# A change to a kernel

A Trainium2 kernel in raw Bass. Each change is traced through the code before it is run; then its result is given, and at the end why.

## The inputs

From the reference program:

~~~python
kernel_name = 'mk_adj_preln_d2_adj_r2_24ec30'
~~~

The reference program's inputs, by name, type and shape:

~~~text
x: float32 [8192, 64]
adj: float32 [8192, 8192]
L0_gnn_t: float32 [1]
L0_gnn_B: float32 [64, 64]
L0_gnn_W1: float32 [65, 128]
L0_gnn_b1: float32 [128]
L0_gnn_W2: float32 [128, 64]
L0_gnn_b2: float32 [64]
L1_gnn_W: float32 [64, 64]
L1_gnn_att_self: float32 [8, 8]
L1_gnn_att_neigh: float32 [8, 8]
L1_gnn_bias: float32 [8, 8]
~~~

## The kernel

This version passes the check below. Parts that the changes do not touch are left out, as marked.

~~~python
from contextlib import ExitStack
import concourse.bass as bass
from concourse import mybir
F32 = mybir.dt.float32
I32 = mybir.dt.int32
U32 = mybir.dt.uint32
ALU = mybir.AluOpType
ACT = mybir.ActivationFunctionType
AX = mybir.AxisListType
P = 128
N = 8192
D = 64
HID = 128
HEADS, HD = 8, 8
NB = N // P
W = 512
S = N // W
TB = W // P
CB = 8
NC = NB // CB
RING = 4
HALF = CB * W // 2
QUAD = 32
FA = D + 2 * HEADS
EPS = 1e-5
SLOPE = 0.2
MASK = 1e10
LEAD = 505.0
HALF_SCORE = 50.0
OG = 8
QG = NB // OG
def build(nc, x, adj, adj_t, w1, w1_t, b1, t_in, w2, b2, b_t, w_gat, w_gat_t, att_self, att_neigh, bias, out):
    with ExitStack() as ctx:
        def sb(name, shape, dt=F32):
            return ctx.enter_context(nc.sbuf_tensor(name, shape, dt))
        def pb(name, shape, dt=F32):
            return ctx.enter_context(nc.psum_tensor(name, shape, dt))
        def sem(name):
            return ctx.enter_context(nc.semaphore(name))
        feats_dram = nc.dram_tensor("feats_dram", (N, D), F32, kind="Internal").ap()
        neigh_dram = nc.dram_tensor("neigh_dram", (HEADS, N), F32, kind="Internal").ap()
        ring = sb("ring", [P, RING * CB * W])
        xb = sb("xb", [P, NB, D])
        ones_cols = sb("ones_cols", [P, QUAD])
        h_t = sb("h_t", [P, N])
        x_pb = sb("x_pb", [P, NB, D])
        x_tq = sb("x_tq", [P, NB, D])
        feats = sb("feats", [P, NB * FA])
        max_lo = sb("max_lo", [P, HALF])
        max_hi = sb("max_hi", [P, HALF])
        cand = sb("cand", [P, TB, NB])
        hidden = sb("hidden", [HID, W])
        acc_sb = sb("acc_sb", [P, W])
        row_sb = sb("row_sb", [P, W])
# ... lines 55 to 59 left out
        h_strip = sb("h_strip", [D, W])
        stat = sb("stat", [P, 4, TB])
        rstd = sb("rstd", [P, TB])
        squares = [acc_sb, row_sb]
        pstat = sb("pstat", [P, 5, NB])
        ident = sb("ident", [P, P])
        b_t_sb = sb("b_t_sb", [D, D])
        w1_sb = sb("w1_sb", [D, HID])
        w2_sb = sb("w2_sb", [HID, D])
        hid_bias = sb("hid_bias", [HID, 4])
        out_bias = sb("out_bias", [P, 1])
        fold_halves = sb("fold_halves", [P, D])
        fold_rows = sb("fold_rows", [P, 1])
        w_ext = sb("w_ext", [D, FA])
        w_gat_t_sb = sb("w_gat_t_sb", [D, D])
        att_diag = sb("att_diag", [D, 2 * HEADS])
        att_col = sb("att_col", [D, 2])
        head_mask = sb("head_mask", [D, HEADS])
# ... lines 78 to 87 left out
        first = sb("first", [P, NB])
        second = sb("second", [P, NB])
        best = sb("best", [P, NB], U32)
        score_max = sb("score_max", [P, S])
        gap = sb("gap", [P, 4, NB])
        good = sb("good", [P, 4])
        flag = sb("flag", [1, 1], I32)
        gathered = x_pb
        acc = [pb(f"acc{i}", [P, W]) for i in range(2)]
        row_sums = pb("row_sums", [P, W])
        ps_hid = pb("ps_hid", [P, W])
        ps_acc_bank = pb("ps_acc_bank", [P, W])
        ps_acc = ps_acc_bank[:, 0:TB * (D + 1)].rearrange("q (t f) -> q t f", f=D + 1)
        ps_xb = pb("ps_xb", [P, TB, D])
        ps_turn = pb("ps_turn", [P, W])
        ps_feat = pb("ps_feat", [P, TB, FA])
        consts_in = sem("consts_in")
        att_in = sem("att_in")
        b_t_in = sem("b_t_in")
        x_in = [sem(f"x_in{k}") for k in range(2)]
        x_tq_in = sem("x_tq_in")
        w_in = sem("w_in")
        pool_const = sem("pool_const")
        dve_const = sem("dve_const")
        w_ext_ready = sem("w_ext_ready")
# ... lines 113 to 117 left out
        pro_recip = sem("pro_recip")
        pro_std = sem("pro_std")
        pro_norm = sem("pro_norm")
        pro_turned = sem("pro_turned")
        pro_h = sem("pro_h")
        pro_xb = sem("pro_xb")
        xb_done = sem("xb_done")
        chunk_in = [sem(f"chunk_in{r}") for r in range(RING)]
        pe_chunk = sem("pe_chunk")
        lo_done = sem("lo_done")
        hi_done = sem("hi_done")
        fold = sem("fold")
        hid_ready = sem("hid_ready")
        hid_done = sem("hid_done")
        strip_h_done = sem("strip_h_done")
        acc_ready = sem("acc_ready")
        acc_copied = sem("acc_copied")
        rows_copied = sem("rows_copied")
        acc_turned = sem("acc_turned")
        acc_tq_done = sem("acc_tq_done")
        chain = sem("chain")
        x1_done = sem("x1_done")
# ... lines 140 to 191 left out
        h_by_block = h_t[0:D, :].rearrange("d (p b) -> d b p", b=NB)
        feats_v = feats[:, :].rearrange("q (t f) -> q t f", f=FA)
        pro_banks = [ps_turn[0:D, :].rearrange("d (k q) -> d k q", q=P),
                     ps_acc_bank[0:D, :].rearrange("d (k q) -> d k q", q=P)]
        def slot(n):
            return ring[:, (n % RING) * CB * W:(n % RING + 1) * CB * W]
        def wide(a, k, n=D):
            return a.unsqueeze(2).to_broadcast([P, k, n])
        block = ctx.enter_context(nc.Block())
        @block.sync
        def _(sp):
            for k, (b0, b1_) in enumerate(((0, 2 * CB), (2 * CB, NB))):
                sp.dma_start(x_pb[:, b0:b1_, :], x_by_p[:, b0:b1_, :]).then_inc(x_in[k], 16)
                if k == 0:
                    sp.dma_start(b_t_sb[:, :], b_t).then_inc(b_t_in, 16)
            for n in range(RING):
                sp.dma_start(slot(n), adj_t[n]).then_inc(chunk_in[n % RING], 16)
            sp.dma_start(x_tq[:, :, :], x_by_q).then_inc(x_tq_in, 16)
            def load(s, c):
                sp.wait_ge(pe_chunk, s * NC + (c - RING + 1))
                sp.wait_ge(hi_done, s * NC + (c - RING + 1))
                sp.sem_inc(sp_past, 1)
                src = adj_t[bass.ds(s * NC + c, 1)].rearrange("a p f -> (a p) f")
                sp.dma_start(slot(c), src).then_inc(chunk_in[c % RING], 16)
            def store_feats(s):
                sp.wait_ge(feat_done, s + 1)
                sp.sem_inc(sp_past, 1)
                sp.dma_start(feats_by_q[:, bass.ds(s * TB, TB), :],
                             feats_v[:, bass.ds(s * TB, TB), 0:D]).then_inc(feat_stored, 16)
            for c in range(RING, NC):
                load(0, c)
            with sp.Fori(1, S) as s:
                for c in range(NC):
                    load(s, c)
                store_feats(s - 1)
            store_feats(S - 1)
            for g in range(QG):
                sp.wait_ge(out_done, g + 1)
                ts = slice(g * OG, (g + 1) * OG)
                sp.dma_start(out_by_q[:, ts, :], gathered[:, ts, :]).then_inc(stored, 16)
            sp.wait_ge(stored, 16 * QG)
            sp.wait_ge(flag_done, 1)
            general = sp.value_load(flag[0:1, 0:1], min_val=0, max_val=1)
            with sp.If(general != 0):
                sp.wait_ge(gen_copied, NB // 4)
                sp.dma_start(neigh_dram, h_t[0:HEADS, :]).then_inc(gen_neigh_stored, 16)
                sp.wait_ge(gen_neigh_stored, 16)
                with sp.Fori(0, NB) as ib:
                    sp.wait_ge(gen_head, ib * HEADS + 1)
                    sp.sem_inc(sp_past, 1)
                    rows = adj.rearrange("(t q) j -> t q j", q=P)[bass.ds(ib, 1)]
                    sp.dma_start(ring[:, 0:N], rows.rearrange("a q j -> (a q) j")).then_inc(gen_row_in, 16)
                    with sp.Fori(0, HEADS) as h:
                        sp.wait_ge(gen_head, ib * HEADS + h + 1)
                        sp.sem_inc(sp_past, 1)
                        sp.dma_start(ring[:, N:2 * N], neigh_dram[bass.ds(h, 1), :].to_broadcast([P, N]))\
                            .then_inc(gen_neigh_in, 16)
                    sp.wait_ge(gen_out, ib + 1)
                    sp.sem_inc(sp_past, 1)
                    dst = out.rearrange("(t q) d -> t q d", q=P)[bass.ds(ib, 1)]
                    sp.dma_start(dst.rearrange("a q d -> (a q) d"), tmp[:, 0, :]).then_inc(gen_stored, 16)
                    sp.wait_ge(gen_stored, ib * 16 + 16)
                    sp.sem_inc(sp_past, 1)
        @block.gpsimd
        def _(pool):
            for n, (dst, value) in enumerate(((ones[:, :], 1.0), (eps[:, :], EPS), (ones_cols[:, :], 1.0),
                                              (out_bias[D:P, :], 0.0),
                                              (head_mask[:, :], 1.0), (ident[:, :], 0.0))):
                pool.memset(dst, value).then_inc(pool_const, 1)
                pool.wait_ge(pool_const, n + 1)
            pool.affine_select(out=ident[:, :], in_=ident[:, :], compare_op=ALU.not_equal, fill=1.0,
                               base=0, pattern=[[-1, P]], channel_multiplier=1).then_inc(pool_const, 1)
            pool.wait_ge(pool_const, 7)
            pool.affine_select(out=head_mask[:, :], in_=head_mask[:, :], compare_op=ALU.is_ge, fill=0.0,
                               base=0, pattern=[[-HD, HEADS]], channel_multiplier=1).then_inc(pool_const, 1)
            pool.wait_ge(pool_const, 8)
            pool.affine_select(out=head_mask[:, :], in_=head_mask[:, :], compare_op=ALU.is_ge, fill=0.0,
                               base=HD - 1, pattern=[[HD, HEADS]], channel_multiplier=-1)\
                .then_inc(pool_const, 1)
            pool.wait_ge(pool_const, 9)
            pool.iota(row_base[:, :], pattern=[[P * P, NB]], base=0, channel_multiplier=P)\
                .then_inc(pool_const, 1)
            for g in range(NC):
                b = slice(g * CB, (g + 1) * CB)
                pool.wait_ge(pro_recip, g + 1)
                pool.tensor_tensor(x_pb[:, b, :], x_pb[:, b, :], wide(pstat[:, 4, b], CB), ALU.mult)\
                    .then_inc(pro_norm, 1)
            with pool.Fori(0, S) as s:
                pool.wait_ge(cls_row_done, s + 1)
                pool.sem_inc(pool_past, 1)
                for k in range(TB):
                    pool.indirect_dma_start(
                        out=cand[:, k, :], out_offset=None, in_=classes,
                        in_offset=bass.IndirectOffsetOnAxis(ap=cls_row[:, k:k + 1], axis=0),
                    ).then_inc(cand_in, 16)
            pool.wait_ge(feat_stored, 16 * S)
            pool.wait_ge(best_done, S - 1)
            for t in range(NB):
                if t == NB - TB:
                    pool.wait_ge(best_done, S)
                pool.indirect_dma_start(
                    out=gathered[:, t, :], out_offset=None, in_=feats_dram,
                    in_offset=bass.IndirectOffsetOnAxis(ap=best[:, t:t + 1], axis=0),
                ).then_inc(got[t // OG], 16)
        @block.scalar
        def _(act):
            act.wait_ge(pool_const, 10)
            def load_weights():
                for dst, src in ((w_gat_t_sb[:, :], w_gat_t), (w1_sb[:, :], w1), (w2_sb[:, :], w2),
                                 (hid_bias[:, 0:1], b1), (hid_bias[:, 1:2], w1_t),
                                 (hid_bias[:, 2:3], t_in.to_broadcast([HID, 1])), (out_bias[0:D, :], b2),
                                 (w_ext[:, 0:D], w_gat), (bias_row[:, :], bias.to_broadcast([P, D]))):
                    act.dma_start(dst, src).then_inc(consts_in, 16)
                act.dma_start(att_col[:, 0:1], att_self).then_inc(att_in, 16)
                act.dma_start(att_col[:, 1:2], att_neigh).then_inc(att_in, 16)
            def square(g):
                act.wait_ge(pro_centred, g + 1)
                if g >= 2:
                    act.wait_ge(pro_var, g - 1)
                act.activation(squares[g % 2][:, :], x_pb[:, g * CB:(g + 1) * CB, :].rearrange("p b d -> p (b d)"),
                               ACT.Square).then_inc(pro_squared, 1)
            def deviation(g):
                act.wait_ge(pro_var, g + 1)
                act.activation(pstat[:, 3, g * CB:(g + 1) * CB], pstat[:, 2, g * CB:(g + 1) * CB], ACT.Sqrt,
                               bias=eps[:, :], scale=1.0 / D).then_inc(pro_std, 1)
            def place(g):
                act.wait_ge(pro_turned, g + 1)
                for half, src in enumerate(pro_banks):
                    b = g * CB + half * 4
                    act.activation(h_by_block[:, b:b + 4, :], src, ACT.Relu).then_inc(pro_h, 1)
                act.wait_ge(pro_xb, g + 1)
                act.copy(xb[:, g * CB:(g + 1) * CB, :],
                         ps_hid[:, :].rearrange("p (b d) -> p b d", d=D)).then_inc(xb_done, 1)
            for g in range(NC + 2):
                if g < NC:
                    square(g)
                if g == 0:
                    load_weights()
                if 1 <= g <= NC:
                    deviation(g - 1)
                if g >= 2:
                    place(g - 2)
            act.wait_ge(w_ext_ready, 1)
            act.copy(w_ext[:, D:FA], ps_feat[0:D, 0, 0:2 * HEADS]).then_inc(w_ext_done, 1)
            def tanh(s):
                act.wait_ge(hid_ready, s + 1)
                act.activation(hidden[:, :], ps_hid[:, :], ACT.Tanh, bias=hid_bias[:, 3:4])\
                    .then_inc(hid_done, 1)
            def strip_h(s):
                act.copy(h_strip[:, :], h_t[0:D, bass.ds(s * W, W)]).then_inc(strip_h_done, 1)
            def finish_strip(s, parity, last=False):
                act.wait_ge(acc_ready, s + 1)
                act.activation(acc_sb[:, :], acc[parity][:, :], ACT.Identity, bias=out_bias[:, :])\
                    .then_inc(acc_copied, 1)
                act.copy(row_sb[:, :], row_sums[:, :]).then_inc(rows_copied, 1)
                act.wait_ge(acc_turned, s + 1)
                act.copy(acc_tq[:, :, :], ps_acc[:, :, :]).then_inc(acc_tq_done, 1)
                if not last:
                    strip_h(s + 1)
                act.wait_ge(var_done, s + 1)
                act.activation(stat[:, 3, :], stat[:, 2, :], ACT.Sqrt, bias=eps[:, :], scale=1.0 / D)\
                    .then_inc(std_done, 1)
                act.wait_ge(h1_turned, s + 1)
                act.activation(h1_t[:, :], (ps_hid if last else ps_turn)[0:D, :], ACT.Relu).then_inc(h1_t_done, 1)
                act.wait_ge(feat_ready, s + 1)
                act.copy(feats[:, bass.ds(s * (TB * FA), TB * FA)],
                         ps_feat[:, :, :].rearrange("q t f -> q (t f)")).then_inc(feat_done, 1)
            strip_h(0)
            act.wait_ge(dve_const, 6)
            tanh(0)
            with act.Fori(0, S // 2 - 1) as r:
                for k in range(2):
                    finish_strip(2 * r + k, k)
                    tanh(2 * r + k + 1)
            finish_strip(S - 2, 0)
# ... lines 367 to 372 left out
                    act.wait_ge(gen_max, n + 1)
                    act.activation(h_t[:, :], h_t[:, :], ACT.Exp, bias=gap[:, 1, 0:1], accum_out=gap[:, 2, 0:1])\
                        .then_inc(gen_exp, 1)
        @block.vector
        def _(dve):
            def constants():
                dve.wait_ge(consts_in, 144)
                dve.wait_ge(att_in, 32)
                dve.wait_ge(pool_const, 10)
                for k in range(2):
                    dve.tensor_scalar(att_diag[:, k * HEADS:(k + 1) * HEADS], head_mask[:, :], att_col[:, k:k + 1],
                                      None, ALU.mult).then_inc(dve_const, 1)
                dve.tensor_tensor(hid_bias[:, 3:4], hid_bias[:, 1:2], hid_bias[:, 2:3], ALU.mult)\
                    .then_inc(dve_const, 1)
                dve.wait_ge(dve_const, 3)
                dve.tensor_tensor(hid_bias[:, 3:4], hid_bias[:, 3:4], hid_bias[:, 0:1], ALU.add)\
                    .then_inc(dve_const, 1)
                dve.tensor_tensor(fold_halves[:, :], ident[:, 0:D], ident[:, D:P], ALU.add).then_inc(dve_const, 1)
                dve.tensor_reduce(fold_rows[:, :], ident[:, :].rearrange("p (a b) -> p b a", b=QUAD)[:, 0, :], AX.X, ALU.add)\
                    .then_inc(dve_const, 1)
            def centre(g):
                b = slice(g * CB, (g + 1) * CB)
                dve.wait_ge(x_in[g >= 2], 16)
                dve.tensor_reduce(pstat[:, 0, b], x_pb[:, b, :], AX.X, ALU.add).then_inc(pro_chain, 1)
                dve.wait_ge(pro_chain, 2 * g + 1)
                dve.tensor_scalar(pstat[:, 1, b], pstat[:, 0, b], -1.0 / D, None, ALU.mult).then_inc(pro_chain, 1)
                dve.wait_ge(pro_chain, 2 * g + 2)
                dve.tensor_tensor(x_pb[:, b, :], x_pb[:, b, :], wide(pstat[:, 1, b], CB), ALU.add)\
                    .then_inc(pro_centred, 1)
            def variance(g):
                b = slice(g * CB, (g + 1) * CB)
                dve.wait_ge(pro_squared, g + 1)
                dve.tensor_reduce(pstat[:, 2, b], squares[g % 2][:, :].rearrange("p (b d) -> p b d", d=D),
                                  AX.X, ALU.add).then_inc(pro_var, 1)
            def reciprocal(g):
                b = slice(g * CB, (g + 1) * CB)
                dve.wait_ge(pro_std, g + 1)
                dve.reciprocal(pstat[:, 4, b], pstat[:, 3, b]).then_inc(pro_recip, 1)
            def fold_chunk(s, c):
                n = s * NC + c
                dve.wait_ge(chunk_in[c % RING], s * (16 * NC // RING) + 16 * (c // RING + 1))
                lo, hi = slot(c)[:, 0:HALF], slot(c)[:, HALF:2 * HALF]
                if c == 0:
                    dve.tensor_tensor(max_lo[:, :], lo, hi, ALU.max).then_inc(hi_done, 1)
                elif c == 1:
                    dve.tensor_tensor(max_hi[:, :], lo, hi, ALU.max).then_inc(hi_done, 1)
                else:
                    dve.wait_ge(hi_done, n)
                    dve.tensor_tensor(max_lo[:, :], max_lo[:, :], lo, ALU.max).then_inc(lo_done, 1)
                    dve.tensor_tensor(max_hi[:, :], max_hi[:, :], hi, ALU.max).then_inc(hi_done, 1)
            def fold_maxima(s):
                dve.wait_ge(hi_done, s * NC + NC)
                dve.wait_ge(lo_done, s * (NC - 2) + NC - 2)
                dve.tensor_tensor(max_lo[:, :], max_lo[:, :], max_hi[:, :], ALU.max).then_inc(fold, 1)
                dve.wait_ge(fold, s * 2 + 1)
                dve.tensor_tensor(max_lo[:, 0:2 * W], max_lo[:, 0:2 * W], max_lo[:, 2 * W:4 * W], ALU.max)\
                    .then_inc(fold, 1)
                dve.wait_ge(fold, s * 2 + 2)
                dve.tensor_tensor(runmax[:, :], max_lo[:, 0:W], max_lo[:, W:2 * W], ALU.max)\
                    .then_inc(runmax_done, 1)
# ... lines 433 to 462 left out
            def residual(s):
                x1 = x_tq[:, bass.ds(s * TB, TB), :]
                c0 = s * 6
                dve.wait_ge(acc_tq_done, s + 1)
                dve.tensor_tensor(tmp[:, :, :], ps_xb[:, :, :],
                                  acc_tq[:, :, D:D + 1].to_broadcast([P, TB, D]), ALU.mult).then_inc(chain, 1)
                dve.wait_ge(chain, c0 + 1)
                dve.tensor_tensor(tmp[:, :, :], acc_tq[:, :, 0:D], tmp[:, :, :], ALU.subtract).then_inc(chain, 1)
                dve.wait_ge(chain, c0 + 2)
                dve.tensor_tensor(x1, x1, tmp[:, :, :], ALU.add).then_inc(x1_done, 1)
                dve.wait_ge(x1_done, s + 1)
                dve.sem_inc(dve_past, 1)
                dve.tensor_reduce(stat[:, 0, :], x1, AX.X, ALU.add).then_inc(chain, 1)
                dve.wait_ge(chain, c0 + 3)
                dve.tensor_scalar(stat[:, 1, :], stat[:, 0, :], -1.0 / D, None, ALU.mult).then_inc(chain, 1)
                dve.wait_ge(chain, c0 + 4)
                dve.tensor_tensor(cen[:, :, :], x1, wide(stat[:, 1, :], TB), ALU.add).then_inc(chain, 1)
                dve.wait_ge(chain, c0 + 5)
                dve.tensor_tensor(tmp[:, :, :], cen[:, :, :], cen[:, :, :], ALU.mult).then_inc(chain, 1)
                dve.wait_ge(chain, c0 + 6)
                dve.tensor_reduce(stat[:, 2, :], tmp[:, :, :], AX.X, ALU.add).then_inc(var_done, 1)
            def scale_h1(s):
                dve.wait_ge(std_done, s + 1)
                dve.reciprocal(rstd[:, :], stat[:, 3, :]).then_inc(h1_done, 1)
                dve.wait_ge(h1_done, 2 * s + 1)
                dve.tensor_tensor(h1[:, :, :], cen[:, :, :], wide(rstd[:, :], TB), ALU.mult).then_inc(h1_done, 1)
            def score_bound(s):
                dve.wait_ge(feat_done, s + 1)
                dve.sem_inc(dve_past, 1)
                dve.tensor_reduce(score_max[:, bass.ds(s, 1)], feats_v[:, bass.ds(s * TB, TB), D:FA], AX.XY,
                                  ALU.max, apply_absolute_value=True).then_inc(score_done, 1)
            def strip(s):
                dve.wait_ge(runmax_done, s)
                for c in range(NC):
                    fold_chunk(s, c)
                    if c == 3:
                        search_classes(s - 1)
                        residual(s - 1)
                    if c == 4:
                        scale_h1(s - 1)
                    if c == 6:
                        search_candidates(s - 1)
                dve.wait_ge(runmax_turned, s)
                fold_maxima(s)
                score_bound(s - 1)
            for g in range(NC + 2):
                if g < NC:
                    centre(g)
                if 1 <= g <= NC:
                    variance(g - 1)
                if g >= 2:
                    reciprocal(g - 2)
                if g >= 3:
                    fold_chunk(0, g - 3)
            constants()
            fold_chunk(0, NC - 1)
            fold_maxima(0)
            dve.wait_ge(x_tq_in, 16)
            with dve.Fori(1, S) as s:
                strip(s)
            residual(S - 1)
            scale_h1(S - 1)
            search_classes(S - 1)
            search_candidates(S - 1)
            score_bound(S - 1)
            dve.wait_ge(top_kept, 2 * S)
            dve.tensor_scalar(gap[:, 1, :], first[:, :], -1.0, MASK, ALU.add, ALU.mult).then_inc(end_chain, 1)
            dve.tensor_scalar(gap[:, 2, :], second[:, :], -1.0, MASK, ALU.add, ALU.mult).then_inc(end_chain, 1)
            dve.wait_ge(end_chain, 2)
            dve.tensor_tensor(gap[:, 3, :], gap[:, 1, :], gap[:, 2, :], ALU.subtract).then_inc(end_chain, 1)
            dve.wait_ge(end_chain, 3)
            dve.tensor_reduce(good[:, 0:1], gap[:, 3, :], AX.X, ALU.min).then_inc(end_chain, 1)
            dve.wait_ge(score_done, S)
            dve.tensor_reduce(good[:, 1:2], score_max[:, :], AX.X, ALU.max).then_inc(end_chain, 1)
            dve.wait_ge(end_chain, 5)
            dve.tensor_scalar(good[:, 2:3], good[:, 0:1], LEAD, None, ALU.is_ge).then_inc(end_chain, 1)
# ... lines 539 to 541 left out
            dve.wait_ge(good_count, 1)
            dve.tensor_scalar(flag[:, :], ps_hid[0:1, 0:1], P - 0.5, None, ALU.is_lt).then_inc(flag_done, 1)
            for g in range(QG):
                ts = slice(g * OG, (g + 1) * OG)
# ... lines 546 to 555 left out
            with dve.If(general != 0):
# ... lines 557 to 563 left out
                with dve.Fori(0, NB) as ib:
                    dve.wait_ge(gen_row_in, ib * 16 + 16)
                    dve.tensor_scalar(row, row, -1.0, MASK, ALU.add, ALU.mult).then_inc(gen_mask, 1)
                    with dve.Fori(0, HEADS) as h:
# ... lines 568 to 586 left out
                        dve.wait_ge(gen_exp, n + 1)
                        dve.reciprocal(gap[:, 3, 1:2], gap[:, 2, 0:1]).then_inc(gen_chain, 1)
                        dve.wait_ge(gen_chain, c0 + 6)
                        dve.wait_ge(gen_sum, n + 1)
                        dve.tensor_scalar(cen[:, 0:1, :].rearrange("q a d -> q (a d)")[:, bass.ds(h * HD, HD)],
                                          ps_hid[:, 0:HD], gap[:, 3, 1:2], None, ALU.mult).then_inc(gen_chain, 1)
                        dve.wait_ge(gen_chain, c0 + 7)
                        dve.sem_inc(gen_head, 1)
                    dve.tensor_tensor(h1[:, 0, :], cen[:, 0, :], bias_row[:, :], ALU.add).then_inc(gen_mask, 1)
                    dve.wait_ge(gen_mask, ib * 2 + 2)
                    dve.scalar_tensor_tensor(tmp[:, 0, :], h1[:, 0, :], 0.0,
                                             x_tq[:, bass.ds(ib, 1), :].rearrange("q a d -> q (a d)"),
                                             ALU.max, ALU.add).then_inc(gen_out, 1)
        @block.tensor
        def _(pe):
            def turn_first(g):
                pe.wait_ge(pro_norm, g + 1)
                if g:
                    pe.wait_ge(pro_h, 2 * g)
                for k in range(CB):
                    last = pe.transpose(pro_banks[k // 4][:, k % 4, :], x_pb[:, g * CB + k, :], ident[:, :])
                last.then_inc(pro_turned, 1)
            def first_xb(g):
                pe.wait_ge(pro_h, 2 * g + 2)
                if g:
                    pe.wait_ge(xb_done, g)
                for k in range(CB):
                    last = pe.matmul(ps_hid[:, k * D:(k + 1) * D], h_by_block[:, g * CB + k, :], b_t_sb[:, :],
                                     start=True, stop=True)
                last.then_inc(pro_xb, 1)
            def products(s, c, parity):
                pe.wait_ge(chunk_in[c % RING], s * (16 * NC // RING) + 16 * (c // RING + 1))
                for b in range(CB):
                    at = (b % 2) * D
                    pe.matmul(acc[parity][at:at + D, :], xb[:, c * CB + b, :], slot(c)[:, b * W:(b + 1) * W],
                              start=(c == 0 and b < 2), stop=(c == NC - 1 and b == CB - 1))
            def sums(c):
                for b in range(CB):
                    at = (b % 4) * QUAD
                    last = pe.matmul(row_sums[at:at + QUAD, :], ones_cols[:, :], slot(c)[:, b * W:(b + 1) * W],
                                     start=(c == 0 and b < 4), stop=(c == NC - 1 and b >= CB - 4))
                last.then_inc(pe_chunk, 1)
            def mlp_hidden(s):
                pe.wait_ge(strip_h_done, s + 1)
                pe.matmul(ps_hid[:, :], w1_sb[:, :], h_strip[:, :], start=True, stop=True).then_inc(hid_ready, 1)
            def mlp_out(s, parity):
                pe.wait_ge(hid_done, s + 1)
                pe.matmul(acc[parity][0:D, :], w2_sb[:, :], hidden[:, :], start=False, stop=True)\
                    .then_inc(acc_ready, 1)
            def turn_sums(s):
                pe.wait_ge(rows_copied, s + 1)
                pe.wait_ge(acc_copied, s + 1)
                for k in range(TB):
                    pe.matmul(ps_acc[:, k, 0:D], acc_sb[:, k * P:(k + 1) * P], fold_halves[:, :],
                              start=True, stop=True)
                    pe.matmul(ps_acc[:, k, D:D + 1], row_sb[:, k * P:(k + 1) * P], fold_rows[:, :],
                              start=True, stop=True)
                for k in range(TB):
                    last = pe.matmul(ps_xb[:, k, :], h_strip[:, k * P:(k + 1) * P], b_t_sb[:, :],
                                     start=True, stop=True)
                last.then_inc(acc_turned, 1)
            def turn_maxima(s):
                pe.wait_ge(runmax_done, s + 1)
                for k in range(TB):
                    last = pe.transpose(ps_turn[:, k * P:(k + 1) * P], runmax[:, k * P:(k + 1) * P], ident[:, :])
                last.then_inc(runmax_turned, 1)
            def turn_h1(s, bank):
                pe.wait_ge(h1_done, 2 * s + 2)
                pe.sem_inc(pe_past, 1)
                for k in range(TB):
                    last = pe.transpose(bank[0:D, k * P:(k + 1) * P], h1[:, k, :], ident[:, :])
                last.then_inc(h1_turned, 1)
            def features(s):
                pe.wait_ge(h1_t_done, s + 1)
                for k in range(TB):
                    last = pe.matmul(ps_feat[:, k, :], h1_t[:, k * P:(k + 1) * P], w_ext[:, :],
                                     start=True, stop=True)
                last.then_inc(feat_ready, 1)
            def strip(s, parity):
                for c in range(NC):
                    products(s, c, parity)
                    if c == 0:
                        turn_maxima(s - 1)
                        pe.wait_ge(rows_copied, s)
                    sums(c)
                    if c == 0:
                        turn_sums(s - 1)
                    if c == 3:
                        turn_h1(s - 1, ps_turn)
                    if c == 4:
                        features(s - 1)
                    if c == 5:
                        mlp_hidden(s)
                mlp_out(s, parity)
            pe.wait_ge(pool_const, 10)
            turn_first(0)
            pe.wait_ge(b_t_in, 16)
            first_xb(0)
            for c in range(NC):
                if c + 1 < NC:
                    turn_first(c + 1)
                pe.wait_ge(xb_done, c + 1)
                products(0, c, 0)
                if c + 1 < NC:
                    first_xb(c + 1)
                sums(c)
                if c == NC - 1:
                    pe.wait_ge(dve_const, 2)
                    pe.matmul(ps_feat[0:D, 0, 0:2 * HEADS], w_gat_t_sb[:, :], att_diag[:, :],
                              start=True, stop=True).then_inc(w_ext_ready, 1)
            pe.wait_ge(w_ext_done, 1)
            mlp_hidden(0)
            mlp_out(0, 0)
            with pe.Fori(0, S // 2 - 1) as r:
                strip(2 * r + 1, 1)
                strip(2 * r + 2, 0)
            strip(S - 1, 1)
            turn_maxima(S - 1)
            turn_sums(S - 1)
            turn_h1(S - 1, ps_hid)
            features(S - 1)
            pe.wait_ge(good_done, 1)
            pe.matmul(ps_hid[0:1, 0:1], good[:, 3:4], ones[:, :], start=True, stop=True).then_inc(good_count, 1)
            pe.wait_ge(flag_done, 1)
            general = pe.value_load(flag[0:1, 0:1], min_val=0, max_val=1)
            with pe.If(general != 0):
                for g in range(NB // 4):
                    if g >= 2:
                        pe.wait_ge(gen_copied, g - 1)
                    for k in range(4):
                        last = pe.transpose(acc[g % 2][0:HEADS, k * P:(k + 1) * P],
                                            feats_v[:, g * 4 + k, D + HEADS:FA], ident[:, :])
                    last.then_inc(gen_turned, 1)
                with pe.Fori(0, NB) as ib:
                    with pe.Fori(0, HEADS) as h:
                        n = ib * HEADS + h
                        def turn(g):
                            if g >= 2:
                                pe.wait_ge(gen_p_copied, n * (NB // 4) + g - 1)
                            for k in range(4):
                                j = g * 4 + k
                                last = pe.transpose(acc[g % 2][:, k * P:(k + 1) * P],
                                                    h_t[:, j * P:(j + 1) * P], ident[:, :])
                            last.then_inc(gen_p_turned, 1)
                        pe.wait_ge(gen_exp, n + 1)
                        turn(0)
                        for g in range(NB // 4):
# ... lines 734 to 736 left out
                            for k in range(4):
                                j = g * 4 + k
                                at = (g % 2) * W + k * P
                                last = pe.matmul(ps_hid[:, 0:HD], max_lo[:, at:at + P],
                                                 feats[:, bass.ds(h * HD + j * FA, HD)],
                                                 start=(j == 0), stop=(j == NB - 1))
                        last.then_inc(gen_sum, 1)
def kernel(x, adj, L0_gnn_t, L0_gnn_B, L0_gnn_W1, L0_gnn_b1, L0_gnn_W2, L0_gnn_b2,
           L1_gnn_W, L1_gnn_att_self, L1_gnn_att_neigh, L1_gnn_bias):
# ... lines 746 to 752 left out
    arrays = {
        "x": x,
        "adj": adj,
        "adj_t": tiles.reshape(S * NC, P, CB * W),
        "w1": w1[0:D],
        "w1_t": w1[D:D + 1].reshape(HID, 1),
        "b1": np.asarray(L0_gnn_b1).reshape(HID, 1),
        "t_in": np.asarray(L0_gnn_t).reshape(1, 1),
        "w2": L0_gnn_W2,
        "b2": np.asarray(L0_gnn_b2).reshape(D, 1),
        "b_t": np.asarray(L0_gnn_B).T,
        "w_gat": w_gat,
        "w_gat_t": w_gat.T,
        "att_self": np.asarray(L1_gnn_att_self).reshape(D, 1),
        "att_neigh": np.asarray(L1_gnn_att_neigh).reshape(D, 1),
        "bias": np.asarray(L1_gnn_bias).reshape(1, D),
# ... lines 769 to 771 left out
    ins = [nc.dram_tensor(n, a.shape, mybir.dt.from_np(a.dtype), kind="ExternalInput").ap() for n, a in arrays.items()]
    out = nc.dram_tensor("out", (N, D), F32, kind="ExternalOutput").ap()
# ... lines 774 to 777 left out
~~~

## The check

Each version is built for the chip and then run in the instruction-level simulator with its race detector on. The run must end, and the outputs must be finite and agree with the reference within bounds. A version can fail by a data race, a semaphore race, a deadlock, NaN or inf, wrong values, a read of memory that it has not written, or a refusal by the build. The simulator fills memory that was never written with NaN and refuses most reads of bytes that still belong to an earlier tile.

## Change 1, to the kernel above

~~~diff
--- before.py
+++ after.py
@@ -40,7 +40,7 @@
         feats_dram = nc.dram_tensor("feats_dram", (N, D), F32, kind="Internal").ap()
         neigh_dram = nc.dram_tensor("neigh_dram", (HEADS, N), F32, kind="Internal").ap()
         ring = sb("ring", [P, RING * CB * W])
-        xb = sb("xb", [P, NB, D])
+        gathered = sb("gathered", [P, NB, D])
         ones_cols = sb("ones_cols", [P, QUAD])
         h_t = sb("h_t", [P, N])
         x_pb = sb("x_pb", [P, NB, D])
@@ -63,12 +63,11 @@
         squares = [acc_sb, row_sb]
         pstat = sb("pstat", [P, 5, NB])
         ident = sb("ident", [P, P])
-        b_t_sb = sb("b_t_sb", [D, D])
+        b_t_twice = sb("b_t_twice", [P, D])
         w1_sb = sb("w1_sb", [D, HID])
         w2_sb = sb("w2_sb", [HID, D])
         hid_bias = sb("hid_bias", [HID, 4])
-        out_bias = sb("out_bias", [P, 1])
-        fold_halves = sb("fold_halves", [P, D])
+        b2_row = sb("b2_row", [P, D])
         fold_rows = sb("fold_rows", [P, 1])
         w_ext = sb("w_ext", [D, FA])
         w_gat_t_sb = sb("w_gat_t_sb", [D, D])
@@ -92,7 +91,6 @@
         gap = sb("gap", [P, 4, NB])
         good = sb("good", [P, 4])
         flag = sb("flag", [1, 1], I32)
-        gathered = x_pb
         acc = [pb(f"acc{i}", [P, W]) for i in range(2)]
         row_sums = pb("row_sums", [P, W])
         ps_hid = pb("ps_hid", [P, W])
@@ -103,7 +101,7 @@
         ps_feat = pb("ps_feat", [P, TB, FA])
         consts_in = sem("consts_in")
         att_in = sem("att_in")
-        b_t_in = sem("b_t_in")
+        x_b2_done = sem("x_b2_done")
         x_in = [sem(f"x_in{k}") for k in range(2)]
         x_tq_in = sem("x_tq_in")
         w_in = sem("w_in")
@@ -130,7 +128,6 @@
         hid_ready = sem("hid_ready")
         hid_done = sem("hid_done")
         strip_h_done = sem("strip_h_done")
-        acc_ready = sem("acc_ready")
         acc_copied = sem("acc_copied")
         rows_copied = sem("rows_copied")
         acc_turned = sem("acc_turned")
@@ -202,8 +199,6 @@
         def _(sp):
             for k, (b0, b1_) in enumerate(((0, 2 * CB), (2 * CB, NB))):
                 sp.dma_start(x_pb[:, b0:b1_, :], x_by_p[:, b0:b1_, :]).then_inc(x_in[k], 16)
-                if k == 0:
-                    sp.dma_start(b_t_sb[:, :], b_t).then_inc(b_t_in, 16)
             for n in range(RING):
                 sp.dma_start(slot(n), adj_t[n]).then_inc(chunk_in[n % RING], 16)
             sp.dma_start(x_tq[:, :, :], x_by_q).then_inc(x_tq_in, 16)
@@ -255,27 +250,25 @@
         @block.gpsimd
         def _(pool):
             for n, (dst, value) in enumerate(((ones[:, :], 1.0), (eps[:, :], EPS), (ones_cols[:, :], 1.0),
-                                              (out_bias[D:P, :], 0.0),
                                               (head_mask[:, :], 1.0), (ident[:, :], 0.0))):
                 pool.memset(dst, value).then_inc(pool_const, 1)
                 pool.wait_ge(pool_const, n + 1)
             pool.affine_select(out=ident[:, :], in_=ident[:, :], compare_op=ALU.not_equal, fill=1.0,
                                base=0, pattern=[[-1, P]], channel_multiplier=1).then_inc(pool_const, 1)
-            pool.wait_ge(pool_const, 7)
+            pool.wait_ge(pool_const, 6)
             pool.affine_select(out=head_mask[:, :], in_=head_mask[:, :], compare_op=ALU.is_ge, fill=0.0,
                                base=0, pattern=[[-HD, HEADS]], channel_multiplier=1).then_inc(pool_const, 1)
-            pool.wait_ge(pool_const, 8)
+            pool.wait_ge(pool_const, 7)
             pool.affine_select(out=head_mask[:, :], in_=head_mask[:, :], compare_op=ALU.is_ge, fill=0.0,
                                base=HD - 1, pattern=[[HD, HEADS]], channel_multiplier=-1)\
                 .then_inc(pool_const, 1)
-            pool.wait_ge(pool_const, 9)
+            pool.wait_ge(pool_const, 8)
             pool.iota(row_base[:, :], pattern=[[P * P, NB]], base=0, channel_multiplier=P)\
                 .then_inc(pool_const, 1)
-            for g in range(NC):
-                b = slice(g * CB, (g + 1) * CB)
-                pool.wait_ge(pro_recip, g + 1)
-                pool.tensor_tensor(x_pb[:, b, :], x_pb[:, b, :], wide(pstat[:, 4, b], CB), ALU.mult)\
-                    .then_inc(pro_norm, 1)
+            pool.wait_ge(consts_in, 176)
+            pool.wait_ge(x_tq_in, 16)
+            pool.tensor_tensor(x_tq[:, :, :], x_tq[:, :, :], b2_row[:, :].unsqueeze(1).to_broadcast([P, NB, D]),
+                               ALU.add).then_inc(x_b2_done, 1)
             with pool.Fori(0, S) as s:
                 pool.wait_ge(cls_row_done, s + 1)
                 pool.sem_inc(pool_past, 1)
@@ -295,11 +288,12 @@
                 ).then_inc(got[t // OG], 16)
         @block.scalar
         def _(act):
-            act.wait_ge(pool_const, 10)
+            act.wait_ge(pool_const, 9)
             def load_weights():
                 for dst, src in ((w_gat_t_sb[:, :], w_gat_t), (w1_sb[:, :], w1), (w2_sb[:, :], w2),
                                  (hid_bias[:, 0:1], b1), (hid_bias[:, 1:2], w1_t),
-                                 (hid_bias[:, 2:3], t_in.to_broadcast([HID, 1])), (out_bias[0:D, :], b2),
+                                 (hid_bias[:, 2:3], t_in.to_broadcast([HID, 1])),
+                                 (b_t_twice[0:D, :], b_t), (b_t_twice[D:P, :], b_t), (b2_row[:, :], b2.to_broadcast([P, D])),
                                  (w_ext[:, 0:D], w_gat), (bias_row[:, :], bias.to_broadcast([P, D]))):
                     act.dma_start(dst, src).then_inc(consts_in, 16)
                 act.dma_start(att_col[:, 0:1], att_self).then_inc(att_in, 16)
@@ -318,10 +312,7 @@
                 act.wait_ge(pro_turned, g + 1)
                 for half, src in enumerate(pro_banks):
                     b = g * CB + half * 4
-                    act.activation(h_by_block[:, b:b + 4, :], src, ACT.Relu).then_inc(pro_h, 1)
-                act.wait_ge(pro_xb, g + 1)
-                act.copy(xb[:, g * CB:(g + 1) * CB, :],
-                         ps_hid[:, :].rearrange("p (b d) -> p b d", d=D)).then_inc(xb_done, 1)
+                    act.copy(h_by_block[:, b:b + 4, :], src).then_inc(pro_h, 1)
             for g in range(NC + 2):
                 if g < NC:
                     square(g)
@@ -340,9 +331,8 @@
             def strip_h(s):
                 act.copy(h_strip[:, :], h_t[0:D, bass.ds(s * W, W)]).then_inc(strip_h_done, 1)
             def finish_strip(s, parity, last=False):
-                act.wait_ge(acc_ready, s + 1)
-                act.activation(acc_sb[:, :], acc[parity][:, :], ACT.Identity, bias=out_bias[:, :])\
-                    .then_inc(acc_copied, 1)
+                act.wait_ge(pe_chunk, s * NC + NC)
+                act.copy(acc_sb[:, :], acc[parity][:, :]).then_inc(acc_copied, 1)
                 act.copy(row_sb[:, :], row_sums[:, :]).then_inc(rows_copied, 1)
                 act.wait_ge(acc_turned, s + 1)
                 act.copy(acc_tq[:, :, :], ps_acc[:, :, :]).then_inc(acc_tq_done, 1)
@@ -356,8 +346,9 @@
                 act.wait_ge(feat_ready, s + 1)
                 act.copy(feats[:, bass.ds(s * (TB * FA), TB * FA)],
                          ps_feat[:, :, :].rearrange("q t f -> q (t f)")).then_inc(feat_done, 1)
+            act.wait_ge(pro_h, 2 * NC)
             strip_h(0)
-            act.wait_ge(dve_const, 6)
+            act.wait_ge(dve_const, 5)
             tanh(0)
             with act.Fori(0, S // 2 - 1) as r:
                 for k in range(2):
@@ -376,9 +367,9 @@
         @block.vector
         def _(dve):
             def constants():
-                dve.wait_ge(consts_in, 144)
+                dve.wait_ge(consts_in, 176)
                 dve.wait_ge(att_in, 32)
-                dve.wait_ge(pool_const, 10)
+                dve.wait_ge(pool_const, 9)
                 for k in range(2):
                     dve.tensor_scalar(att_diag[:, k * HEADS:(k + 1) * HEADS], head_mask[:, :], att_col[:, k:k + 1],
                                       None, ALU.mult).then_inc(dve_const, 1)
@@ -387,7 +378,6 @@
                 dve.wait_ge(dve_const, 3)
                 dve.tensor_tensor(hid_bias[:, 3:4], hid_bias[:, 3:4], hid_bias[:, 0:1], ALU.add)\
                     .then_inc(dve_const, 1)
-                dve.tensor_tensor(fold_halves[:, :], ident[:, 0:D], ident[:, D:P], ALU.add).then_inc(dve_const, 1)
                 dve.tensor_reduce(fold_rows[:, :], ident[:, :].rearrange("p (a b) -> p b a", b=QUAD)[:, 0, :], AX.X, ALU.add)\
                     .then_inc(dve_const, 1)
             def centre(g):
@@ -404,10 +394,13 @@
                 dve.wait_ge(pro_squared, g + 1)
                 dve.tensor_reduce(pstat[:, 2, b], squares[g % 2][:, :].rearrange("p (b d) -> p b d", d=D),
                                   AX.X, ALU.add).then_inc(pro_var, 1)
-            def reciprocal(g):
+            def normalise(g):
                 b = slice(g * CB, (g + 1) * CB)
                 dve.wait_ge(pro_std, g + 1)
                 dve.reciprocal(pstat[:, 4, b], pstat[:, 3, b]).then_inc(pro_recip, 1)
+                dve.wait_ge(pro_recip, g + 1)
+                dve.scalar_tensor_tensor(x_pb[:, b, :], x_pb[:, b, :], 0.0, wide(pstat[:, 4, b], CB),
+                                         ALU.max, ALU.mult).then_inc(pro_norm, 1)
             def fold_chunk(s, c):
                 n = s * NC + c
                 dve.wait_ge(chunk_in[c % RING], s * (16 * NC // RING) + 16 * (c // RING + 1))
@@ -511,13 +504,13 @@
                 if 1 <= g <= NC:
                     variance(g - 1)
                 if g >= 2:
-                    reciprocal(g - 2)
+                    normalise(g - 2)
                 if g >= 3:
                     fold_chunk(0, g - 3)
             constants()
             fold_chunk(0, NC - 1)
             fold_maxima(0)
-            dve.wait_ge(x_tq_in, 16)
+            dve.wait_ge(x_b2_done, 1)
             with dve.Fori(1, S) as s:
                 strip(s)
             residual(S - 1)
@@ -606,43 +599,43 @@
                 for k in range(CB):
                     last = pe.transpose(pro_banks[k // 4][:, k % 4, :], x_pb[:, g * CB + k, :], ident[:, :])
                 last.then_inc(pro_turned, 1)
-            def first_xb(g):
-                pe.wait_ge(pro_h, 2 * g + 2)
-                if g:
-                    pe.wait_ge(xb_done, g)
-                for k in range(CB):
-                    last = pe.matmul(ps_hid[:, k * D:(k + 1) * D], h_by_block[:, g * CB + k, :], b_t_sb[:, :],
-                                     start=True, stop=True)
-                last.then_inc(pro_xb, 1)
             def products(s, c, parity):
                 pe.wait_ge(chunk_in[c % RING], s * (16 * NC // RING) + 16 * (c // RING + 1))
                 for b in range(CB):
                     at = (b % 2) * D
-                    pe.matmul(acc[parity][at:at + D, :], xb[:, c * CB + b, :], slot(c)[:, b * W:(b + 1) * W],
-                              start=(c == 0 and b < 2), stop=(c == NC - 1 and b == CB - 1))
+                    last = pe.matmul(acc[parity][at:at + D, :], x_pb[:, c * CB + b, :], slot(c)[:, b * W:(b + 1) * W],
+                                     start=(c == 0 and b < 2), stop=(c == NC - 1 and b >= CB - 2))
+                return last
             def sums(c):
                 for b in range(CB):
                     at = (b % 4) * QUAD
                     last = pe.matmul(row_sums[at:at + QUAD, :], ones_cols[:, :], slot(c)[:, b * W:(b + 1) * W],
                                      start=(c == 0 and b < 4), stop=(c == NC - 1 and b >= CB - 4))
+                return last
+            def chunk(s, c, parity, first=False):
+                if c % 2:
+                    pe.wait_ge(chunk_in[c % RING], s * (16 * NC // RING) + 16 * (c // RING + 1))
+                    sums(c)
+                last = products(s, c, parity)
+                if c % 2 == 0:
+                    if c == 0 and not first:
+                        pe.wait_ge(rows_copied, s)
+                    last = sums(c)
                 last.then_inc(pe_chunk, 1)
             def mlp_hidden(s):
                 pe.wait_ge(strip_h_done, s + 1)
                 pe.matmul(ps_hid[:, :], w1_sb[:, :], h_strip[:, :], start=True, stop=True).then_inc(hid_ready, 1)
-            def mlp_out(s, parity):
-                pe.wait_ge(hid_done, s + 1)
-                pe.matmul(acc[parity][0:D, :], w2_sb[:, :], hidden[:, :], start=False, stop=True)\
-                    .then_inc(acc_ready, 1)
             def turn_sums(s):
                 pe.wait_ge(rows_copied, s + 1)
                 pe.wait_ge(acc_copied, s + 1)
-                for k in range(TB):
-                    pe.matmul(ps_acc[:, k, 0:D], acc_sb[:, k * P:(k + 1) * P], fold_halves[:, :],
-                              start=True, stop=True)
-                    pe.matmul(ps_acc[:, k, D:D + 1], row_sb[:, k * P:(k + 1) * P], fold_rows[:, :],
-                              start=True, stop=True)
-                for k in range(TB):
-                    last = pe.matmul(ps_xb[:, k, :], h_strip[:, k * P:(k + 1) * P], b_t_sb[:, :],
+                pe.wait_ge(hid_done, s + 1)
+                for k in range(TB):
+                    at = slice(k * P, (k + 1) * P)
+                    pe.matmul(ps_acc[:, k, 0:D], acc_sb[:, at], b_t_twice[:, :], start=True, stop=False)
+                    pe.matmul(ps_acc[:, k, 0:D], hidden[:, at], w2_sb[:, :], start=False, stop=True)
+                    pe.matmul(ps_acc[:, k, D:D + 1], row_sb[:, at], fold_rows[:, :], start=True, stop=True)
+                for k in range(TB):
+                    last = pe.matmul(ps_xb[:, k, :], h_strip[:, k * P:(k + 1) * P], b_t_twice[0:D, :],
                                      start=True, stop=True)
                 last.then_inc(acc_turned, 1)
             def turn_maxima(s):
@@ -664,39 +657,27 @@
                 last.then_inc(feat_ready, 1)
             def strip(s, parity):
                 for c in range(NC):
-                    products(s, c, parity)
-                    if c == 0:
+                    if c == 1:
                         turn_maxima(s - 1)
-                        pe.wait_ge(rows_copied, s)
-                    sums(c)
-                    if c == 0:
                         turn_sums(s - 1)
+                    chunk(s, c, parity)
                     if c == 3:
                         turn_h1(s - 1, ps_turn)
                     if c == 4:
                         features(s - 1)
                     if c == 5:
                         mlp_hidden(s)
-                mlp_out(s, parity)
-            pe.wait_ge(pool_const, 10)
-            turn_first(0)
-            pe.wait_ge(b_t_in, 16)
-            first_xb(0)
             for c in range(NC):
-                if c + 1 < NC:
-                    turn_first(c + 1)
-                pe.wait_ge(xb_done, c + 1)
-                products(0, c, 0)
-                if c + 1 < NC:
-                    first_xb(c + 1)
-                sums(c)
-                if c == NC - 1:
-                    pe.wait_ge(dve_const, 2)
-                    pe.matmul(ps_feat[0:D, 0, 0:2 * HEADS], w_gat_t_sb[:, :], att_diag[:, :],
-                              start=True, stop=True).then_inc(w_ext_ready, 1)
+                pe.wait_ge(pro_norm, c + 1)
+                chunk(0, c, 0, first=True)
+                if c == 0:
+                    pe.wait_ge(pool_const, 9)
+                turn_first(c)
+            pe.wait_ge(dve_const, 2)
+            pe.matmul(ps_feat[0:D, 0, 0:2 * HEADS], w_gat_t_sb[:, :], att_diag[:, :],
+                      start=True, stop=True).then_inc(w_ext_ready, 1)
             pe.wait_ge(w_ext_done, 1)
             mlp_hidden(0)
-            mlp_out(0, 0)
             with pe.Fori(0, S // 2 - 1) as r:
                 strip(2 * r + 1, 1)
                 strip(2 * r + 2, 0)
@@ -759,7 +740,7 @@
         "b1": np.asarray(L0_gnn_b1).reshape(HID, 1),
         "t_in": np.asarray(L0_gnn_t).reshape(1, 1),
         "w2": L0_gnn_W2,
-        "b2": np.asarray(L0_gnn_b2).reshape(D, 1),
+        "b2": np.asarray(L0_gnn_b2).reshape(1, D),
         "b_t": np.asarray(L0_gnn_B).T,
         "w_gat": w_gat,
         "w_gat_t": w_gat.T,
~~~

### Trace

1. The diff, in order.
   - Buffers: `xb` goes and `gathered` gets its own [P, NB, D] buffer. `b_t_sb` becomes `b_t_twice` [P, D]. `out_bias` and `fold_halves` go, and `b2_row` arrives.
   - Semaphores: `x_b2_done` replaces `b_t_in`, and `acc_ready` goes.
   - sync: the `b_t` load goes.
   - gpsimd: one memset fewer, waits renumbered. Normalisation is removed and `x_tq += b2_row` is added.
   - scalar: eleven constant DMAs, and `place` is a plain copy with no `xb` copy. `finish_strip` waits on `pe_chunk`. A `pro_h` wait precedes `strip_h(0)`.
   - vector: constants lose one op, and `normalise` does relu and scale in place.
   - tensor: `first_xb` and `mlp_out` go. `products` reads `x_pb`, `chunk` alternates order, `turn_sums` applies B and W2, and the prologue is reordered.
   - host: b2 is reshaped to (1, D).

2. Algebra. Formerly xb = h·Bᵀ and acc = xbᵀ·adj. Now acc = hᵀ·adj, with even b on partitions 0–63 and odd b on 64–127. `acc_sb[:, at]` against `b_t_twice` contracts over 128 rows, which adds both halves times Bᵀ. W2 enters by `hidden[:, at]` with `w2_sb`: K=128, output [128, 64]. b2 moves into `x_tq`, which residual adds. The subtracted term still uses `ps_xb` = h·Bᵀ. Since rstd > 0, max(x,0)·rstd equals relu(x·rstd). Block b of `x_pb` holds node p·NB+b, the order `h_by_block` gave `xb`. The values agree.

3. Pool counts. Five memsets give 1..5. The ident select gives 6, the head_mask selects give 7 and 8, and iota gives 9. Waits 6, 7, 8 precede the next op each time, and ACT, DVE and PE wait for 9. Consistent.

4. Constant DMAs: w_gat_t, w1, w2, b1, w1_t, t_in (6), two b_t, b2 (9), w_gat, bias (11). 11·16 = 176, matching both waits. `dve_const` is 2+1+1+1 = 5, and ACT waits for 5. The hid_bias mult is still third.

5. Are `ones_cols` bytes ordered before `sums(0)`, which now precedes PE's `pool_const` wait? PE first waits `pro_norm` 1. DVE reaches that only after `pro_std` 1 from ACT, whose first line is `act.wait_ge(pool_const, 9)`. The memset is therefore complete. `ident` is waited for before `turn_first(0)`. Closed.

6. `normalise(g)` in place. ACT's Square read of the block is finished because variance(g) waited `pro_squared` g+1. The centred write is covered by the same chain. The reciprocal is waited through `pro_recip` g+1 before use; the Trainium skill warns that consecutive Vector ops need such a wait. The immediate 0.0 plus two SBUF tensors starting at partition 0 is a legal form, with no quadrant mismatch. PE waits `pro_norm` c+1 before block c.

7. Prologue progress.
   - Chunks 0–3 are preloaded. Chunk 4 needs `pe_chunk` 1 and `hi_done` 1; the latter comes at DVE g=3.
   - PE chunk 0 needs `pro_norm` 1 (DVE g=2). `turn_first(1)` needs `pro_h` 2, ACT place(0) at ACT g=2, which needs `pro_turned` 1, after chunk 0. Met.
   - Middle: place(4) at ACT g=6 needs chunk 4. DVE g=3 needs only square(3) and deviation(1), both before it.
   - Last: fold_chunk(0,6) at DVE g=9 needs chunk 6, hence `pe_chunk` 3 and `hi_done` 3 (g=5). Chunk 7 needs `pe_chunk` 4 and `hi_done` 4 (g=6). No cycle.

8. Prologue banks. ps_turn and ps_acc_bank are rewritten by `turn_first(g)` only after `pro_h` 2g. Is place(7)'s read ordered before `turn_maxima(0)`? ACT waits `pro_h` 16, then strip_h(0) increments `strip_h_done`, which `mlp_hidden(0)` waits for. That closes both banks, and h_t's write before its strided read.

9. `finish_strip(s)` waits `pe_chunk` 8s+8. For s=0 that is 8, set by chunk 7. It is odd, so sums run first and the final product increments; the Trainium skill says MATMULs complete in program order, so both banks are final. For s=15 it is 128. PE's chunk 0 of the next strip writes the other acc bank, and its sums wait `rows_copied`, so ACT's reads of acc and row_sums meet no writer. Reuse of acc[parity] two strips later follows `acc_copied` in `turn_sums`.

10. `pe_chunk` and ring slots. Does the odd order release a slot early? The increment is on the chunk's last matmul in either order. `load` for chunk 4 of strip s waits 8s+1, so slot 0 is free. Closed.

11. `turn_sums(s)` waits `rows_copied`, `acc_copied` and `hid_done` s+1. tanh(s) needs `mlp_hidden(s)`, at c=5 of strip s, earlier on PE, and finish_strip(s-1), whose features are at c=4. Trip s=1: turn_sums(0) in strip 1 needs tanh(0), after `mlp_hidden(0)`. Last: turn_sums(15) needs tanh(15), by symmetry after finish_strip(14); the call itself lies in a left-out line. `hidden` is overwritten by tanh(s+1) only after ACT saw `acc_turned` s+1. `hid_done` 1 also carries `dve_const` 5, hence fold_rows, w2_sb and b_t_twice.

12. PSUM flags in ps_acc. For each k: start=True, start=False on the same 64 columns, then start=True on column D. The Trainium skill says a starting matmul clears bits over the bank, not data. The two-matmul group is finished before the next start, so earlier k keep their data. In acc, starts at b=0 and b=1 cover different quadrants. Right values.

13. `x_tq`: Pool waits `x_tq_in` 16 and constants 176, adds in place, and DVE waits `x_b2_done` before its loop. All operands are SBUF. Pool's inputs come from ACT and SP, neither of which waits on this op. The broadcast of (1, D) matches `bias`.

14. `gathered` is written by indirect DMAs into a buffer with no other early user, while `x_pb` stays intact for products through strip 15. Space: 16 KiB swapped for 16 KiB, 512 B for 512 B, less 4 B. No growth.

15. `w_ext`: `dve_const` 2 carries the constants wait, so w_gat_t_sb is present. ps_feat is copied before `w_ext_done`. search_classes and search_candidates are left out, and kernel partly; no printed line of theirs is altered beyond b2.

16. Nothing traced stays open. The riskiest new access is `products` reading `x_pb` straight after DVE's in-place normalise, closed by `pe.wait_ge(pro_norm, c + 1)`; next is the acc_sb copy, closed by `act.wait_ge(pe_chunk, s * NC + NC)`. The forecast is a pass.

Verdict before the run: it passes the check (chance of passing: 88 in 100).

### Result

The version passed the check.

## Why change 1 passed

A near version failed with a data race:

~~~text
RaceCondition: Single-core race (core 0)
READ(h_t) without proper synchronization with prior op WRITE(h_t) which is Activation instruction #44, but this READ is only synchronized with Activation instructions through #43.
Prior Instruction I-590 : ACT TensorCopy wait:S[pro_turned]>=8 out=[dt.float32@h_t_set+56:[[8192, 64], [1, 4], [64, 128]]] in=[dt.float32@ps_turn_set:[[512, 64], [1, 512]]]  update:S[pro_h]++1
Current Instruction I-594 : ACT TensorCopy out=[dt.float32@h_strip_set:[[512, 64], [1, 512]]] in=[dt.float32@h_t_set:[[8192, 64], [1, 512]]]  update:S[strip_h_done]++1
~~~

From that version to this one:

~~~diff
--- before.py
+++ after.py
@@ -347,4 +347,5 @@
                 act.copy(feats[:, bass.ds(s * (TB * FA), TB * FA)],
                          ps_feat[:, :, :].rearrange("q t f -> q (t f)")).then_inc(feat_done, 1)
+            act.wait_ge(pro_h, 2 * NC)
             strip_h(0)
             act.wait_ge(dve_const, 5)
@@ -612,5 +613,5 @@
                                      start=(c == 0 and b < 4), stop=(c == NC - 1 and b >= CB - 4))
                 return last
-            def chunk(s, c, parity):
+            def chunk(s, c, parity, first=False):
                 if c % 2:
                     pe.wait_ge(chunk_in[c % RING], s * (16 * NC // RING) + 16 * (c // RING + 1))
@@ -618,4 +619,6 @@
                 last = products(s, c, parity)
                 if c % 2 == 0:
+                    if c == 0 and not first:
+                        pe.wait_ge(rows_copied, s)
                     last = sums(c)
                 last.then_inc(pe_chunk, 1)
@@ -667,5 +670,5 @@
             for c in range(NC):
                 pe.wait_ge(pro_norm, c + 1)
-                chunk(0, c, 0)
+                chunk(0, c, 0, first=True)
                 if c == 0:
                     pe.wait_ge(pool_const, 9)
~~~

Removing `first_xb` and the `xb` copy took an unnoticed fence away. Before, PE waited `pro_h` 2g+2 and `place` then waited `pro_xb`, so ACT had proof that its own `h_t` writes were complete before `strip_h(0)`. In the new prologue, the last PE wait on `pro_h` is in `turn_first(7)`, for 14. Nothing there covers the two copies of group 7, counts 15 and 16.

The near version shows the gap. I-590 writes `h_t` from offset 56, four columns in every 64. I-594 reads columns 0 to 511, which include 56 to 59, 120 to 123 and so on. The message says the read is synchronized only through #43, while the write is #44. Here `act.wait_ge(pro_h, 2 * NC)` waits for 16 before the read. The rule comes from the message: program order on ACT does not order a read after a write. The Trainium skill likewise says a same-engine read-after-write needs a semaphore.

The differing lines also restore `pe.wait_ge(rows_copied, s)` before the even chunk's `sums(0)`. Without it, PE could overwrite `row_sums` during ACT's copy, because the next `rows_copied` wait is then the one in `turn_sums(s - 1)`, at c == 1, after `sums(0)`. The near run stopped on `h_t` and does not name that pair; a race there is likely, but not run. The original kernel had this wait before `sums(c)`.

On a chip. No chip run of this version is shown, and a pass in the simulator leaves that open.

The trace in hindsight. The forecast was right. Step 8 decided it: ACT waits `pro_h` 16, which orders "h_t's write before its strided read", exactly the pair of the near message. Its word "strided" is wrong for the read: `strip_h(0)` reads columns 0 to 511 without gaps, and the write is the strided access. Step 9 closed the `row_sums` overwrite through `rows_copied`.

Step 7 is false in "DVE g=3 needs only square(3) and deviation(1)": at g=3 DVE runs variance(2), which waits `pro_squared` 3, set by square(2). The progress conclusion stands, and the run ended.

Step 11 rested partly on a left-out line for tanh(15). The pass settles, for the simulator, the deadlock question of step 7, that call in step 11, and the values of steps 2 and 12. Step 16 ranked other accesses as riskiest and did not name the `h_t` read.

To carry over. When a change removes a round trip through another engine, check whether that trip also fenced the first engine's own earlier writes. Look for a wait with the full count before that engine reads them back, and check that a wait still precedes each bank overwrite when matmuls are reordered.
